# A change to a kernel

A Trainium2 kernel in Tile for eight cores. Each change is traced through the code before it is run; then its result is given, and at the end why.

## The inputs

From the reference program:

~~~python
kernel_name = 'mk_xattn_ffn_d1_seqx_r4_bf0003'
~~~

The reference program's inputs, by name, type and shape, before any split over the cores:

~~~text
x: bfloat16 [32, 112, 256]
ctx_768: bfloat16 [32, 375, 192]
L0_xattn_Wq: bfloat16 [256, 512]
L0_xattn_Wk: bfloat16 [192, 512]
L0_xattn_Wv: bfloat16 [192, 512]
L0_xattn_Wout: bfloat16 [512, 256]
L0_xattn_bout: bfloat16 [256]
L0_ffn_Wr: bfloat16 [256, 8]
L0_ffn_rb: bfloat16 [8]
L0_ffn_W1: bfloat16 [8, 256, 512]
L0_ffn_W2: bfloat16 [8, 512, 256]
L0_ffn_W3: bfloat16 [8, 256, 512]
L0_ffn_Ws1: bfloat16 [256, 512]
L0_ffn_Ws2: bfloat16 [512, 256]
L0_ffn_Ws3: bfloat16 [256, 512]
~~~

## The kernel

This version passes the check below.

~~~python
import concourse.bass as bass
import concourse.tile as tile
from concourse import mybir
from concourse import replica_groups as rg
from concourse import dve_ops
from concourse.masks import make_identity, make_upper_triangular
BF = mybir.dt.bfloat16
F32 = mybir.dt.float32
HF = mybir.dt.float16
ACT = mybir.ActivationFunctionType
ALU = mybir.AluOpType
AX = mybir.AxisListType
NB, T, D, S, C, H, DH = 4, 112, 256, 375, 192, 8, 64
J = 125
TOK = NB * T
E, HID = 8, 512
HT = 2 * T
BIG = 3.0e38
NMIN = 32
ETS = mybir.EngineType
GENG = [ETS.PE, ETS.Activation, ETS.DVE, ETS.Pool]
SHARD = ("core_a", "core_b", "hbm")
def input_shard_spec():
    return {"x": (SHARD, None, None), "ctx_768": (SHARD, None, None)}
def kernel(tc, ins, outs):
    nc = tc.nc
    x_in, ctx_in = ins["x"], ins["ctx_768"]
    out = outs[0]
    with tc.sbuf_pool(name="const", bufs=1) as cp, tc.sbuf_pool(name="work", bufs=3) as wp:
        x = cp.tile([T, NB, D], BF, name="x")
        ctx = cp.tile([J, NB, 3, C], BF, name="ctx")
        wq = cp.tile([128, 2, 512], BF, name="wq")
        wk = cp.tile([96, 2, 512], BF, name="wk")
        wv = cp.tile([96, 2, 512], BF, name="wv")
        wo = cp.tile([128, 4, D], BF, name="wo")
        cr = ctx_in[:, :, :].rearrange("b (p r) c -> p b r c", r=3)
        nc.sync.dma_start(out=ctx[:, 0:1], in_=cr[:, 0:1])
        nc.scalar.dma_start(out=x[:], in_=x_in[:, :, :].rearrange("b t d -> t b d"))
        nc.sync.dma_start(out=wk[:], in_=ins["L0_xattn_Wk"][:, :].rearrange("(k p) n -> p k n", p=96))
        nc.scalar.dma_start(out=wq[:], in_=ins["L0_xattn_Wq"][:, :].rearrange("(k p) n -> p k n", p=128))
        nc.sync.dma_start(out=wv[:], in_=ins["L0_xattn_Wv"][:, :].rearrange("(k p) n -> p k n", p=96))
        nc.sync.dma_start(out=ctx[:, 1:4], in_=cr[:, 1:4])
        bout = cp.tile([T, D], BF, name="bout")
        rb = cp.tile([T, E], BF, name="rb")
        wr = cp.tile([128, 2, E], BF, name="wr")
        nc.sync.dma_start(out=bout[:], in_=ins["L0_xattn_bout"][:].unsqueeze(0).to_broadcast([T, D]))
        nc.sync.dma_start(out=rb[:], in_=ins["L0_ffn_rb"][:].unsqueeze(0).to_broadcast([T, E]))
        nc.sync.dma_start(out=wr[:], in_=ins["L0_ffn_Wr"][:, :].rearrange("(k p) n -> p k n", p=128))
        nc.sync.dma_start(out=wo[:], in_=ins["L0_xattn_Wout"][:, :].rearrange("(k p) n -> p k n", p=128))
        ident = cp.tile([128, 128], BF, name="ident")
        w1 = cp.tile([128, 9, 2, HID], BF, name="w1")
        w3 = cp.tile([128, 9, 2, HID], BF, name="w3")
        w2 = cp.tile([128, 9, 4, D], BF, name="w2")
        nc.sync.dma_start(out=w1[:, 8], in_=ins["L0_ffn_Ws1"][:, :].rearrange("(k p) n -> p k n", p=128))
        nc.sync.dma_start(out=w3[:, 8], in_=ins["L0_ffn_Ws3"][:, :].rearrange("(k p) n -> p k n", p=128))
        nc.sync.dma_start(out=w2[:, 8], in_=ins["L0_ffn_Ws2"][:, :].rearrange("(k p) n -> p k n", p=128))
        for e in range(E):
            nc.sync.dma_start(out=w1[:, e], in_=ins["L0_ffn_W1"][e, :, :].rearrange("(k p) n -> p k n", p=128))
            nc.sync.dma_start(out=w3[:, e], in_=ins["L0_ffn_W3"][e, :, :].rearrange("(k p) n -> p k n", p=128))
            nc.sync.dma_start(out=w2[:, e], in_=ins["L0_ffn_W2"][e, :, :].rearrange("(k p) n -> p k n", p=128))
        idh = cp.tile([128, 128], HF, name="idh")
        mhalf = cp.tile([T, NB], F32, name="mhalf")
        qT = cp.tile([128, 4, TOK], HF, name="qT")
        kT = cp.tile([128, 4, NB, S], HF, name="kT")
        v = cp.tile([J, NB, 3, H, DH + 1], HF, name="v")
        ctxT = cp.tile([96, NB, 2, 3, J], BF, name="ctxT")
        xb = cp.tile([T, NB, D], F32, name="xb")
        oT = cp.tile([128, NB, 4, T], HF, name="oT")
        x1 = cp.tile([T, NB, D], F32, name="x1")
        xnT = cp.tile([128, 2, TOK], HF, name="xnT")
        x2T = cp.tile([128, 2, TOK], HF, name="x2T")
        mv = cp.tile([T, 2, NB, 2], F32, name="mv")
        rz = cp.tile([T, NB, 2, 4], F32, name="rz")
        rs = cp.tile([T, 2, NB], F32, name="rs")
        def ln_stats(src, i, b):
            st = wp.tile([T, 6], F32, name="bnst")
            nc.vector.bn_stats(out=st[:], in_=src)
            nc.vector.bn_aggr(out=mv[:, i, b, :], in_=st[:])
        def ln_rstd(i, lo, hi):
            nc.vector.tensor_scalar(out=rs[:, i, lo:hi], in0=mv[:, i, lo:hi, 1], scalar1=1e-5, scalar2=None, op0=ALU.add)
            nc.gpsimd.tensor_tensor(out=rs[:, i, lo:hi], in0=rs[:, i, lo:hi], in1=mhalf[:, 0:hi - lo], op=ALU.pow)
        def ln_apply(dst, src, i, b):
            nc.vector.tensor_scalar(out=dst, in0=src, scalar1=mv[:, i, b, 0:1], scalar2=rs[:, i, b:b + 1], op0=ALU.subtract, op1=ALU.mult)
        xn = cp.tile([T, NB, D], HF, name="xn")
        x2 = cp.tile([128, NB, D], HF, name="x2")
        yT = [cp.tile([128, 2, 704], BF, name=f"yT{i}") for i in range(2)]
        mine = cp.tile([T, NB, D], BF, name="mine")
        every = cp.tile([T, NB, 8, D], BF, name="every")
        orr = out[:, :, :].rearrange("(r b) t d -> t b r d", r=8)
        zz = cp.tile([128, 512], BF, name="zz")
        lt = cp.tile([T, T], BF, name="lt")
        ones = cp.tile([T, 128], BF, name="ones")
        iota1 = cp.tile([128, 256], BF, name="iota1")
        iota8 = cp.tile([T, E], F32, name="iota8")
        slots = cp.tile([T, 2 * HT], HF, name="slots")
        exs = [cp.tile([J, 3, 2, 4, 128], BF, name=f"ex{i}") for i in range(2)]
        class Half:
            pass
        ybuf = [cp.tile([128, 2, 256], BF, name=f"ye{i}") for i in range(5)]
        hs = []
        for i in range(2):
            q = Half()
            q.i, q.b0, q.t0 = i, 2 * i, i * HT
            q.rkm = cp.tile([128, 2, E], F32, name=f"rkm{i}")
            q.ns, q.offv = {}, {}
            q.sp = [nc.tensor.shape_register(i * E + e) for e in range(E)]
            q.sa = [nc.scalar.shape_register(i * E + e) for e in range(E)]
            q.sv = [nc.vector.shape_register(i * E + e) for e in range(E)]
            q.sw = [nc.vector.shape_register(16 + i * E + e) for e in range(E)]
            hs.append(q)
        A, B = hs
        with tc.psum_pool(name="ps", bufs=4) as pp:
            def consts():
                for t in exs:
                    nc.gpsimd.memset(t[:, :, :, :, T:128], 0.0)
                nc.gpsimd.memset(v[:, :, :, :, DH:DH + 1], 1.0)
                nc.gpsimd.tensor_tensor(out=xb[:], in0=x[:], in1=bout[:].unsqueeze(1).to_broadcast([T, NB, D]), op=ALU.add)
                nc.gpsimd.memset(x2[96:128], 0.0)
                nc.gpsimd.memset(ones[:], 1.0)
                make_upper_triangular(nc, lt[:], val=1.0, diag=False)
                nc.gpsimd.iota(iota1[:], pattern=[[1, 256]], base=1, channel_multiplier=0, allow_small_or_imprecise_dtypes=True)
                nc.gpsimd.iota(iota8[:], pattern=[[1, E]], base=0, channel_multiplier=0, allow_small_or_imprecise_dtypes=True)
                nc.gpsimd.iota(slots[:], pattern=[[1, 2 * HT]], base=0, channel_multiplier=0, allow_small_or_imprecise_dtypes=True)
                for q in hs:
                    nc.gpsimd.memset(q.rkm[:], 0.0)
                for t in ybuf:
                    nc.gpsimd.memset(t[:], 0.0)
            def load_ctx(b, eng="v"):
                pt = pp.tile([96, 2, 3, 128], BF, name="mm")
                for r in range(3):
                    for k in range(2):
                        nc.tensor.transpose(pt[:, k, r, 0:J], ctx[:, b, r, k * 96:(k + 1) * 96], ident[:J, :J])
                (nc.scalar.copy if eng == "a" else nc.vector.tensor_copy)(out=ctxT[:, b], in_=pt[:, :, :, 0:J])
            def kproj(b, m, eng):
                pk = pp.tile([128, S], F32, name="mm")
                for k in range(2):
                    nc.tensor.matmul(pk[:], wk[:, k, m * 128:(m + 1) * 128], ctxT[:, b, k].rearrange("p r j -> p (r j)"), start=k == 0, stop=k == 1)
                if eng == "a":
                    nc.scalar.copy(out=kT[:, m, b, :], in_=pk[:])
                else:
                    nc.vector.tensor_copy(out=kT[:, m, b, :], in_=pk[:])
            def vproj(b, r, eng):
                pv = pp.tile([J, 512], F32, name="mm")
                for k in range(2):
                    nc.tensor.matmul(pv[:], ctxT[:, b, k, r, :], wv[:, k, :], start=k == 0, stop=k == 1)
                src = pv[:].rearrange("p (h d) -> p h d", h=H)
                if eng == "a":
                    nc.scalar.copy(out=v[:, b, r, :, 0:DH], in_=src)
                else:
                    nc.vector.tensor_copy(out=v[:, b, r, :, 0:DH], in_=src)
            def qtrans(h):
                pt = pp.tile([128, 2, HT], HF, name="mm")
                for b in range(2):
                    for k in range(2):
                        nc.tensor.transpose(pt[:, k, b * T:(b + 1) * T], xn[:, 2 * h + b, k * 128:(k + 1) * 128], idh[:T, :T])
                nc.vector.tensor_copy(out=xnT[:, :, h * HT:(h + 1) * HT], in_=pt[:])
            def qproj(h, m, eng):
                hs_ = slice(h * HT, (h + 1) * HT)
                pq = pp.tile([128, HT], F32, name="mm")
                for k in range(2):
                    nc.tensor.matmul(pq[:], wq[:, k, m * 128:(m + 1) * 128], xnT[:, k, hs_], start=k == 0, stop=k == 1)
                (nc.scalar.copy if eng == "a" else nc.vector.tensor_copy)(out=qT[:, m, hs_], in_=pq[:])
            def scores(b, r):
                ex = exs[b % 2]
                if 1:
                    s = pp.tile([J, 2, 512], F32, name="s", bufs=2)
                    for m in range(4):
                        for g in range(2):
                            nc.tensor.matmul(s[:, g, m * T:(m + 1) * T], kT[g * 64:(g + 1) * 64, m, b, r * J:(r + 1) * J],
                                             qT[g * 64:(g + 1) * 64, m, b * T:(b + 1) * T], start=True, stop=True)
                    nc.scalar.activation(out=ex[:, r, :, :, 0:T], in_=s[:, :, 0:4 * T].rearrange("p g (m t) -> p g m t", m=4), func=ACT.Exp, scale=0.125)
            def av(b):
                ex = exs[b % 2]
                pos_[b] = []
                for g in range(2):
                    po = pp.tile([128, 4, 128], F32, name="mm")
                    for m in range(4):
                        for r in range(3):
                            nc.tensor.matmul(po[:, m, 0:DH + 1], ex[:, r, g, m, :], v[:, b, r, 2 * m + g, :], start=r == 0, stop=r == 2)
                    pos_[b].append(po)
            def norm(b):
                o = wp.tile([T, 4, 2, DH], HF, name="o", bufs=2)
                for g, po in enumerate(pos_[b]):
                    nc.vector.reciprocal(out=rz[:, b, g], in_=po[0:T, :, DH])
                for g, po in enumerate(pos_[b]):
                    nc.vector.tensor_tensor(out=o[:, :, g], in0=po[0:T, :, 0:DH], in1=rz[:, b, g].unsqueeze(2).to_broadcast([T, 4, DH]), op=ALU.mult)
                os_[b] = o
            def otrans(b, eng="v"):
                pt = pp.tile([128, 4, T], HF, name="mm")
                for m in range(4):
                    nc.tensor.transpose(pt[:, m, :], os_[b][:, m].rearrange("p g d -> p (g d)"), idh[:T, :T])
                (nc.scalar.copy if eng == "a" else nc.vector.tensor_copy)(out=oT[:, b], in_=pt[:])
            os_, pos_ = {}, {}
            def oproj(b):
                px = pp.tile([T, D], F32, name="mm")
                for m in range(4):
                    nc.tensor.matmul(px[:], oT[:, b, m, :], wo[:, m, :], start=m == 0, stop=m == 3)
                nc.vector.tensor_tensor(out=x1[:, b, :], in0=px[:], in1=xb[:, b, :], op=ALU.add)
            def stats2(b, fill=iter(())):
                st = wp.tile([T, 6], F32, name="bnst")
                nc.vector.bn_stats(out=st[:], in_=x1[:, b, :])
                next(fill, None)
                nc.vector.bn_aggr(out=mv[:, 1, b, :], in_=st[:])
                next(fill, None)
                ln_rstd(1, b, b + 1)
                for _ in fill:
                    pass
            def ln2(b):
                ln_apply(x2[0:T, b, :], x1[:, b, :], 1, b)
            def x2t(b, eng="v"):
                pt = pp.tile([128, 2, T], HF, name="mm")
                for k in range(2):
                    nc.tensor.transpose(pt[:, k, :], x2[0:T, b, k * 128:(k + 1) * 128], idh[:T, :T])
                (nc.scalar.copy if eng == "a" else nc.vector.tensor_copy)(out=x2T[:, :, b * T:(b + 1) * T], in_=pt[:])
            def ptile(shape, dt=F32):
                return pp.tile(shape, dt, name="mm")
            def safe1(q):
                z = rz[:, q.b0:q.b0 + 2].rearrange("p b g m -> p (b g m)")
                q.cok = wp.tile([T, 2, 16], BF, name="cok", bufs=1)
                nc.gpsimd.tensor_scalar(out=q.cok[:, 0], in0=z, scalar1=1e-30, scalar2=None, op0=ALU.is_ge)
                nc.gpsimd.tensor_scalar(out=q.cok[:, 1], in0=z, scalar1=1e20, scalar2=None, op0=ALU.is_le)
            def safe2(q):
                pc = ptile([1, 32])
                nc.tensor.matmul(pc[:], ones[:, 0:1], q.cok[:].rearrange("p k z -> p (k z)"), start=True, stop=True)
                q.cnt = wp.tile([1, 1], mybir.dt.int32, name="cnt")
                with nc.allow_low_precision(reason="a count up to 3584"):
                    nc.vector.tensor_reduce(out=q.cnt[:], in_=pc[:], axis=AX.X, op=ALU.add)
            def guard(q):
                _, vals = nc.values_load_multi_w_load_instructions(q.cnt[:], engines=GENG, min_val=0, max_val=32 * T,
                                                                   skip_runtime_bounds_check_because="a sum of 32 x 112 zeros and ones")
                with tc.If(vals[0] < 32 * T, preferred_fallthrough_block=False):
                    for b in (q.b0, q.b0 + 1):
                        exact(b)
                    if q.i:
                        w = wp.tile([1, 1], F32, name="f")
                        nc.scalar.activation(out=w[:], in_=x1[0:1, 0, 0:1], func=ACT.Silu)
            def exact(b):
                p, pn = (mine[:, 2 * i:2 * i + 2, :].rearrange("p b d -> p (b d)")[:, 0:S] for i in range(2))
                pT = yT[1][0:J, 0, 0:3 * T].rearrange("p (r t) -> p r t", r=3)
                of = yT[1][:, 1, 0:4 * T].rearrange("p (m t) -> p m t", m=4)
                for m in range(4):
                    for g in range(2):
                        gs = slice(g * 64, (g + 1) * 64)
                        ps = ptile([T, S])
                        nc.tensor.matmul(ps[:], qT[gs, m, b * T:(b + 1) * T], kT[gs, m, b, :], start=True, stop=True)
                        f = wp.tile([T, 4], F32, name="f")
                        nc.vector.tensor_reduce(out=f[:, 0:1], in_=ps[:], axis=AX.X, op=ALU.max)
                        nc.vector.tensor_scalar(out=f[:, 1:2], in0=f[:, 0:1], scalar1=-0.125, scalar2=None, op0=ALU.mult)
                        nc.scalar.activation(out=p, in_=ps[:], func=ACT.Exp, bias=f[:, 1:2], scale=0.125, accum_out=f[:, 2:3])
                        nc.vector.reciprocal(out=f[:, 3:4], in_=f[:, 2:3])
                        nc.vector.tensor_scalar(out=pn, in0=p, scalar1=f[:, 3:4], scalar2=None, op0=ALU.mult)
                        pt = ptile([J, 3, T], BF)
                        for r in range(3):
                            nc.tensor.transpose(pt[:, r], pn[:, r * J:(r + 1) * J], ident[:T, :T])
                        nc.scalar.copy(out=pT, in_=pt[:])
                        po = ptile([64, T])
                        for r in range(3):
                            nc.tensor.matmul(po[:], v[:, b, r, 2 * m + g, 0:DH], pT[:, r], start=r == 0, stop=r == 2)
                        nc.scalar.copy(out=of[gs, m], in_=po[:])
                px = ptile([T, D])
                for m in range(4):
                    nc.tensor.matmul(px[:], of[:, m], wo[:, m, :], start=m == 0, stop=m == 3)
                nc.vector.tensor_tensor(out=x1[:, b, :], in0=px[:], in1=xb[:, b, :], op=ALU.add)
                stats2(b)
                ln2(b)
                x2t(b)
            def route1(q):
                q.pl = ptile([T, 2, E])
                for b in range(2):
                    for k in range(2):
                        nc.tensor.matmul(q.pl[:, b, :], x2T[:, k, q.t0 + b * T:q.t0 + (b + 1) * T], wr[:, k, :], start=k == 0, stop=k == 1)
                sel = wp.tile([T, 2, E], F32, name="sel")
                lg = wp.tile([T, 2, E], F32, name="lg", bufs=1)
                yield
                nc.vector.scalar_tensor_tensor(out=sel[:], in0=q.pl[:], scalar=0.0625, in1=rb[:].unsqueeze(1).to_broadcast([T, 2, E]), op0=ALU.mult, op1=ALU.add)
                yield
                nc.scalar.copy(out=lg[:], in_=q.pl[:])
                mx = wp.tile([T, 2, 8], F32, name="mx")
                ix = wp.tile([T, 2, 8], mybir.dt.uint32, name="ix")
                yield
                for b in range(2):
                    nc.vector.max(out=mx[:, b], in_=sel[:, b])
                yield
                for b in range(2):
                    nc.vector.max_index(out=ix[:, b], in_max=mx[:, b], in_values=sel[:, b])
                yield
                idx = wp.tile([T, 2, 2], F32, name="idx")
                nc.vector.tensor_copy(out=idx[:].rearrange("p k b -> p b k"), in_=ix[:, :, 0:2])
                yield
                G = wp.tile([T, 2, 4, E], BF, name="G")
                q.G = G
                i8 = iota8[:].unsqueeze(1).to_broadcast([T, 4, E])
                ib = idx[:].rearrange("p k b -> p (k b)").unsqueeze(2).to_broadcast([T, 4, E])
                nc.vector.tensor_tensor(out=G[:, 0], in0=i8, in1=ib, op=ALU.is_equal)
                nc.vector.tensor_tensor(out=G[:, 1], in0=i8, in1=ib, op=ALU.is_gt)
                yield
                q.M = wp.tile([T, 2, 2, E], BF, name="M")
                nc.vector.tensor_tensor(out=q.M[:], in0=G[:, :, 0:2], in1=G[:, :, 2:4], op=ALU.add)
                df = wp.tile([T, 2, E], F32, name="df")
                t2 = wp.tile([T, 2, E], F32, name="t2")
                dl = q.dl = wp.tile([T, 2], F32, name="dl")
                nc.vector.tensor_tensor(out=df[:], in0=G[:, 0, 0:2], in1=G[:, 0, 2:4], op=ALU.subtract)
                yield
                nc.vector.tensor_tensor(out=t2[:], in0=df[:], in1=lg[:], op=ALU.mult)
                yield
                nc.vector.tensor_reduce(out=dl[:], in_=t2[:], axis=AX.X, op=ALU.add)
            def route2(q):
                M = q.M
                rk = ptile([128, 4, 2 * E])
                q.rk = rk
                cn = rk[:, 2, :].rearrange("p (s e) -> p s e", s=2)
                for b in range(2):
                    nc.tensor.matmul(cn, ones[:], M[:, :, b, :], start=b == 0, stop=b == 1)
                nc.tensor.matmul(rk[0:T, 0, 0:E], lt[:], M[:, 0, 0, :], start=True, stop=True)
                nc.tensor.matmul(rk[0:T, 0, E:2 * E], lt[:], M[:, 0, 1, :], start=True, stop=False)
                nc.tensor.matmul(rk[0:T, 0, E:2 * E], ones[:, 0:T], M[:, 0, 0, :], start=False, stop=True)
                yield
                ci = wp.tile([1, 2, E], mybir.dt.int32, name="ci")
                nc.vector.tensor_scalar(out=ci[:, 0], in0=rk[0:1, 2, 0:E], scalar1=float(NMIN), scalar2=None, op0=ALU.max)
                nc.vector.tensor_copy(out=ci[:, 1], in_=rk[0:1, 2, E:2 * E])
                q.ci = ci
                yield
                nc.vector.scalar_tensor_tensor(out=q.rkm[0:T], in0=rk[0:T, 0, :].rearrange("p (b e) -> p b e", b=2), scalar=1.0, in1=M[:, 0], op0=ALU.add, op1=ALU.mult)
                q.pos = wp.tile([T, 2, E], F32, name="pos")
                offc = wp.tile([T, E], F32, name="offc")
                nc.vector.tensor_copy(out=offc[:], in_=rk[0:T, 2, E:2 * E])
                yield
                nc.vector.tensor_tensor(out=q.pos[:], in0=rk[0:T, 0, :].rearrange("p (b e) -> p b e", b=2), in1=offc[:].unsqueeze(1).to_broadcast([T, 2, E]), op=ALU.add)
            def route3(q):
                th = wp.tile([T, 2], F32, name="th")
                nc.scalar.activation(out=th[:], in_=q.dl[:], func=ACT.Tanh, scale=0.03125)
                q.w = wp.tile([T, 2, 2], F32, name="w")
                for k, sg in ((0, 1.0), (1, -1.0)):
                    nc.gpsimd.tensor_scalar(out=q.w[:, k], in0=th[:], scalar1=sg, scalar2=1.0, op0=ALU.mult, op1=ALU.add)
            def late_regs(q):
                _, v4 = nc.values_load_multi_w_load_instructions(q.ci[:, 1, 4:8], engines=[ETS.DVE], min_val=0, max_val=2 * HT,
                                                                 skip_runtime_bounds_check_because="a prefix sum of counts of 448 slots")
                q.offv = {4 + i: v4[i] for i in range(1, 4)}
            def regs(q, engs):
                why = "a count of tokens, at least NMIN, or a prefix sum of counts of 448 slots"
                for e in engs:
                    if e == ETS.Pool:
                        _, q.off = nc.values_load_multi_w_load_instructions(q.ci[:, 1], engines=[e], min_val=0, max_val=2 * HT, skip_runtime_bounds_check_because=why)
                    else:
                        _, q.ns[e] = nc.values_load_multi_w_load_instructions(q.ci[:, 0], engines=[e], min_val=NMIN, max_val=HT, skip_runtime_bounds_check_because=why)
            def shapes(q, h, engs):
                r = slice(h, h + 4)
                for e in engs:
                    ns = q.ns[e][r]
                    if e == ETS.PE:
                        nc.tensor.move_shape(q.sp[r], [[(1, n)] for n in ns])
                    elif e == ETS.DVE:
                        nc.vector.move_shape(q.sv[r], [[(1, n)] for n in ns])
                        nc.vector.move_shape(q.sw[r], [[(1, n), (256, 2)] for n in ns])
                    else:
                        nc.scalar.move_shape(q.sa[r], [[(1, n), (256, 2)] for n in ns])
            def places(q):
                pk = wp.tile([T, 2, 2, E], F32, name="pk")
                nc.vector.tensor_tensor(out=pk[:], in0=q.G[:, 0].rearrange("p (k b) e -> p k b e", k=2),
                                        in1=q.pos[:].unsqueeze(1).to_broadcast([T, 2, 2, E]), op=ALU.mult)
                pkr = wp.tile([T, 2, 2], F32, name="pkr")
                nc.vector.tensor_reduce(out=pkr[:].rearrange("p k b -> p (k b)"), in_=pk[:].rearrange("p k b e -> p (k b) e"), axis=AX.X, op=ALU.add)
                yield
                oh = wp.tile([T, 2, 2, 2 * HT], HF, name="oh", bufs=2)
                q.PT = wp.tile([T, 4, HT], HF, name="PT", bufs=2)
                for b in range(2):
                    for k in range(2):
                        nc.vector.tensor_scalar(out=oh[:, b, k], in0=slots[:], scalar1=pkr[:, k, b:b + 1], scalar2=q.w[:, k, b:b + 1], op0=ALU.is_equal, op1=ALU.mult)
                        yield
                for h in range(2):
                    pr = ptile([T, 2, HT])
                    for c in range(2):
                        for b in range(2):
                            for k in range(2):
                                nc.tensor.matmul(pr[:, c, b * T:(b + 1) * T], oh[:, b, k, (2 * h + c) * T:(2 * h + c + 1) * T], idh[0:T, 0:T], start=k == 0, stop=k == 1)
                    (nc.vector.tensor_copy if q.i else nc.scalar.copy)(out=q.PT[:, 2 * h:2 * h + 2], in_=pr[:, :, :])
                    yield
            def shared_up(q, pr, defer=False, pool=False):
                if pr == 0:
                    q.hTs = wp.tile([128, 4, 256], BF, name="hTs", bufs=2)
                hT = q.hTs
                if 1:
                    pt = pp.tile([128, 2, 2, 256], F32, name="s", bufs=2)
                    for i, w in ((0, w3), (1, w1)):
                        for j in range(2):
                            m = pr * 2 + j
                            for k in range(2):
                                nc.tensor.matmul(pt[:, i, j, 0:HT], w[:, 8, k, m * 128:(m + 1) * 128], x2T[:, k, q.t0:q.t0 + HT], start=k == 0, stop=k == 1)
                    sl = wp.tile([128, 2, 256], BF, name="sl")
                    nc.scalar.activation(out=sl[:, :, 0:HT], in_=pt[:, 0, :, 0:HT], func=ACT.Silu)
                    if pool:
                        up_ = yT[q.i][:].bitcast(F32)
                        nc.scalar.copy(out=up_[:, :, 0:HT], in_=pt[:, 1, :, 0:HT])
                        nc.gpsimd.tensor_tensor(out=hT[:, pr * 2:pr * 2 + 2, 0:HT], in0=up_[:, :, 0:HT], in1=sl[:, :, 0:HT], op=ALU.mult)
                        return
                    mul = lambda: nc.vector.tensor_tensor(out=hT[:, pr * 2:pr * 2 + 2, 0:HT], in0=pt[:, 1, :, 0:HT], in1=sl[:, :, 0:HT], op=ALU.mult)
                    return mul if defer else mul()
            def shared_down(q, b):
                hT = q.hTs
                if 1:
                    py = ptile([T, D])
                    for m in range(4):
                        nc.tensor.matmul(py[:], hT[:, m, b * T:(b + 1) * T], w2[:, 8, m, :], start=m == 0, stop=m == 3)
                    nc.vector.tensor_tensor(out=x1[:, q.b0 + b, :], in0=py[:], in1=x1[:, q.b0 + b, :], op=ALU.add)
            st = {}
            def pick(q, e):
                sv = q.sv[e]
                P = wp.tile([128, 2, 256], BF, name="P", bufs=4)
                st[q.i, e] = P
                for b in range(2):
                    nc.vector.tensor_scalar(out=P[:, b, 0:HT].shape_from_register(sv), in0=iota1[:, 0:HT].shape_from_register(sv),
                                            scalar1=q.rkm[:, b, e:e + 1], scalar2=None, op0=ALU.is_equal)
            def gather(q, e):
                sp, sa = q.sp[e], q.sa[e]
                P = st[q.i, e]
                g = ptile([128, 2, 256])
                for c in range(2):
                    for b in range(2):
                        nc.tensor.matmul(g[:, c, 0:HT].shape_from_register(sp), x2[:, q.b0 + b, c * 128:(c + 1) * 128], P[:, b, 0:HT].shape_from_register(sp),
                                         start=b == 0, stop=b == 1)
                xg = wp.tile([128, 2, 256], BF, name="xg", bufs=5)
                nc.scalar.activation(out=xg[:, :, 0:HT].shape_from_register(sa), in_=g[:, :, 0:HT].shape_from_register(sa), func=ACT.Copy)
                st[q.i, e] = [xg, None]
            def up(q, e, pr):
                sp, sa, sw = q.sp[e], q.sa[e], q.sw[e]
                xg = st[q.i, e][0]
                if pr == 0:
                    st[q.i, e][1] = wp.tile([128, 4, 256], BF, name="hT", bufs=4)
                hT = st[q.i, e][1]
                pt = pp.tile([128, 2, 2, 256], F32, name="s", bufs=2)
                for i, w in ((0, w3), (1, w1)):
                    for j in range(2):
                        m = pr * 2 + j
                        for k in range(2):
                            nc.tensor.matmul(pt[:, i, j, 0:HT].shape_from_register(sp), w[:, e, k, m * 128:(m + 1) * 128],
                                             xg[:, k, 0:HT].shape_from_register(sp), start=k == 0, stop=k == 1)
                sl = wp.tile([128, 2, 256], BF, name="sl")
                nc.scalar.activation(out=sl[:, :, 0:HT].shape_from_register(sa), in_=pt[:, 0, :, 0:HT].shape_from_register(sa), func=ACT.Silu)
                nc.vector.custom_op(dve_ops.TENSOR_MUL_SAT, out=hT[:, pr * 2:pr * 2 + 2, 0:HT].shape_from_register(sw), in0=pt[:, 1, :, 0:HT].shape_from_register(sw),
                                    in1=sl[:, :, 0:HT].shape_from_register(sw), s0=BIG, s1=-BIG)
            def down(q, e):
                sp, sv = q.sp[e], q.sv[e]
                xg, hT = st.pop((q.i, e))
                y = ptile([128, 2, 256])
                for c in range(2):
                    for m in range(4):
                        nc.tensor.matmul(y[:, c, 0:HT].shape_from_register(sp), w2[:, e, m, c * 128:(c + 1) * 128], hT[:, m, 0:HT].shape_from_register(sp),
                                         start=m == 0, stop=m == 3)
                ye = ybuf[(q.i * E + e) % len(ybuf)]
                if q.i and e < 5:
                    nc.vector.tensor_copy(out=ye[:, :, 0:HT].shape_from_register(q.sw[e]), in_=y[:, :, 0:HT].shape_from_register(q.sw[e]))
                else:
                    nc.scalar.activation(out=ye[:, :, 0:HT].shape_from_register(q.sa[e]), in_=y[:, :, 0:HT].shape_from_register(q.sa[e]), func=ACT.Copy)
                if e in q.offv:
                    nc.vector.tensor_copy(out=yT[q.i][:, :, bass.ds(q.offv[e], HT)], in_=ye[:, :, 0:HT])
                else:
                    nc.gpsimd.tensor_copy(out=yT[q.i][:, :, bass.ds(q.off[e], HT)], in_=ye[:, :, 0:HT])
            def combine(q, cc):
                ys = wp.tile([T, 4, D], BF, name="ys", bufs=1)
                for h in range(2):
                    pt = None if q.i else ptile([T, 2, D], BF)
                    for c in range(2 * h, 2 * h + 2):
                        if q.i:
                            pt = pp.tile([T, 1, D], BF, name="s", bufs=2) if h else ptile([T, 1, D], BF)
                        for k in range(2):
                            nc.tensor.transpose(pt[:, 0 if q.i else c % 2, k * 128:(k + 1) * 128], yT[q.i][:, k, c * T:(c + 1) * T], ident[:])
                        if q.i:
                            (nc.vector.tensor_copy if c % 2 else nc.scalar.copy)(out=ys[:, c], in_=pt[:, 0])
                    if not q.i:
                        (nc.vector.tensor_copy if h else nc.scalar.copy)(out=ys[:, 2 * h:2 * h + 2], in_=pt[:])
                    yield
                for b in range(2):
                    py = ptile([T, D])
                    for c in range(4):
                        nc.tensor.matmul(py[:], q.PT[:, c, b * T:(b + 1) * T], ys[:, c, :], start=c == 0, stop=c == 3)
                    bb = q.b0 + b
                    nc.vector.scalar_tensor_tensor(out=mine[:, bb], in0=py[:], scalar=0.5, in1=x1[:, bb, :], op0=ALU.mult, op1=ALU.add)
                    yield
            def send(cc, bs, queues):
                n = 4
                for arm in tc.SwitchCoreId([ETS.Pool] + list(dict.fromkeys(e for e, _ in queues))):
                    rank = arm.logical % 8
                    pas = [rg.PhysicalAddress.from_phys(rg.logical_to_physical_core_id(arm.logical - rank + r, arm.node_id_4), node_id=arm.node_id_4) for r in range(8)]
                    masks = [rg.get_dma_mask_from_physical(p.phys, pas[0].phys) for p in pas]
                    for b in bs:
                        cc.remote_dma(every[:, b, rank], mine[:, b], remote_sem=cc.sems[2 * b + rank // n], pid=pas[0].pnc, routing_id=pas[0].rid, dma_engine_mask=masks[rank])
                    if rank == 0:
                        for g, (_, queue) in enumerate(queues):
                            for b in bs:
                                rs_ = slice(n * g, n * g + n)
                                cc.wait_inc(cc.sems[2 * b + g], sum(bin(m).count("1") for m in masks[rs_]), acquire=[every[:, b, rs_]])
                                queue.dma_start(out=orr[:, b, rs_], in_=every[:, b, rs_])
            def warm(n, cols=512, tag="mm"):
                pd = pp.tile([128, 512] if tag == "mm" else [128, 1024], F32, name=tag, bufs=4 if tag == "mm" else 2)
                for _ in range(n):
                    nc.tensor.matmul(pd[:, 0:cols], zz[:, 0:128], zz[:, 0:cols], start=True, stop=True)
            def attention():
                make_identity(nc, ident[:])
                nc.gpsimd.memset(mhalf[:], -0.5)
                nc.vector.memset(zz[:], 0.0)
                nc.vector.tensor_copy(out=idh[:], in_=ident[:])
                warm(5)
                load_ctx(0)
                warm(2)
                for b in range(2):
                    ln_stats(x[:, b, :], 0, b)
                ln_rstd(0, 0, 2)
                for m in range(4):
                    kproj(0, m, "a")
                ln_stats(x[:, 2, :], 0, 2)
                for b in range(2):
                    ln_apply(xn[:, b, :], x[:, b, :], 0, b)
                vproj(0, 0, "a")
                qtrans(0)
                ln_stats(x[:, 3, :], 0, 3)
                ln_rstd(0, 2, NB)
                consts()
                vproj(0, 1, "a")
                for m in range(4):
                    qproj(0, m, "a" if m % 2 else "v")
                load_ctx(1)
                scores(0, 0)
                scores(0, 1)
                vproj(0, 2, "v")
                for b in range(2, NB):
                    ln_apply(xn[:, b, :], x[:, b, :], 0, b)
                ra = route1(A)
                def ra1(k):
                    for _ in range(k):
                        next(ra, None)
                for b in range(3):
                    kproj(b + 1, 0, "v")
                    if b == 2:
                        safe2(A)
                    if b:
                        ln2(b - 1)
                    kproj(b + 1, 1, "a")
                    if b == 0:
                        scores(0, 2)
                    kproj(b + 1, 2, "v")
                    if b == 2:
                        av(b)
                        norm(b)
                        x2t(b - 1, "a")
                        kproj(b + 1, 3, "a")
                        guard(A)
                        ra1(2)
                        otrans(b)
                        ra1(1)
                    else:
                        kproj(b + 1, 3, "a")
                    if b == 1:
                        av(b)
                        norm(b)
                        x2t(b - 1, "a")
                    if b < 2:
                        load_ctx(b + 2)
                    if b == 0:
                        qtrans(1)
                        av(0)
                        norm(0)
                    scores(b + 1, 0)
                    scores(b + 1, 1)
                    if b == 0:
                        qproj(1, 0, "v")
                    if b == 1:
                        otrans(b)
                    vproj(b + 1, 0, "v" if b else "a")
                    if b == 2:
                        ra1(3)
                    if b == 0:
                        otrans(b)
                    if b == 1:
                        safe1(A)
                    if b == 0:
                        qproj(1, 1, "v")
                    vproj(b + 1, 1, "a")
                    if b == 2:
                        ra1(2)
                    oproj(b)
                    if b == 0:
                        qproj(1, 2, "v")
                    if b == 2:
                        vproj(b + 1, 2, "a")
                        scores(b + 1, 2)
                        rank = route2(A)
                        next(rank)
                        stats2(b, rank)
                        regs(A, [ETS.DVE, ETS.Pool])
                        shapes(A, 0, [ETS.DVE])
                        A.rest = ra
                    else:
                        stats2(b)
                        vproj(b + 1, 2, "a")
                        scores(b + 1, 2)
                    if b == 0:
                        qproj(1, 3, "v")
            def ffn(cc):
                rb_ = route1(B)
                def rb1(k):
                    for _ in range(k):
                        next(rb_, None)
                tw = wp.tile([1, 1], F32, name="f")
                nc.scalar.activation(out=tw[:], in_=x1[0:1, 0, 0:1], func=ACT.Silu)
                regs(A, [ETS.Activation])
                shapes(A, 0, [ETS.Activation])
                mul0 = shared_up(A, 0, True)
                av(3)
                norm(3)
                shared_up(A, 1, pool=True)
                regs(A, [ETS.PE])
                shapes(A, 0, [ETS.PE])
                pick(A, 0)
                ln2(2)
                otrans(3)
                gather(A, 0)
                x2t(2, "a")
                safe1(B)
                pick(A, 1)
                mul0()
                oproj(3)
                gather(A, 1)
                stats2(3, A.rest)
                pick(A, 2)
                shapes(A, 4, [ETS.DVE, ETS.Activation, ETS.PE])
                items = [(A, 0), (A, 1), (A, 2), (B, -1)] + [(A, e) for e in range(3, E)] + [(B, e) for e in range(E)]
                n = len(items)
                pa, pb, ca, cb = places(A), places(B), combine(A, cc), combine(B, cc)
                def go_up(i, pr):
                    if i < n:
                        q, e = items[i]
                        shared_up(q, pr, pool=pr == 1) if e < 0 else up(q, e, pr)
                def go_pick(i):
                    if i < n and items[i][1] >= 0:
                        pick(*items[i])
                def go_gather(i):
                    if i < n and items[i][1] >= 0:
                        gather(*items[i])
                def go_down(i):
                    if i >= 0:
                        q, e = items[i]
                        if e < 0:
                            shared_down(q, 0)
                        else:
                            down(q, e)
                def nx(g, k=1):
                    return lambda: [next(g, None) for _ in range(k)]
                AL = [ETS.DVE, ETS.Activation, ETS.PE]
                mid = {2: [nx(rb_, 2)]}
                pre = {0: [lambda: shared_down(A, 0), lambda: ln2(3), lambda: safe2(B)], 1: [lambda: x2t(3, "v"), lambda: route3(A)], 2: [nx(rb_, 5)], 3: [nx(rb_, 9)],
                       4: [lambda: [None for _ in route2(B)]], 5: [nx(pa)], 6: [nx(pa)], 7: [nx(pa)], 8: [nx(pa), lambda: shapes(B, 4, AL)], 9: [nx(pa), nx(pb)],
                       10: [nx(pa), nx(pb)], 11: [nx(pa), nx(pb)], 12: [nx(pb)], 13: [nx(pb)], 15: [nx(pb)], 16: [nx(pb)]}
                post = {0: [lambda: shared_down(A, 1)], 1: [lambda: guard(B)],
                        4: [lambda: regs(B, AL + [ETS.Pool]), lambda: route3(B)], 5: [lambda: shapes(B, 0, AL)], 6: [lambda: shared_down(B, 1)],
                        11: [nx(ca)], 12: [nx(ca)], 13: [nx(ca)], 14: [nx(ca, 2), lambda: send(cc, (0, 1), [(ETS.SP, nc.sync)] * 2), lambda: late_regs(B)]}
                def run(table, i):
                    for f in table.get(i, ()):
                        f()
                for i in range(n + 2):
                    go_up(i, 0)
                    go_pick(i + 3)
                    run(mid, i)
                    go_up(i, 1)
                    if i:
                        go_gather(i + 2)
                    run(pre, i)
                    if not i:
                        go_gather(i + 2)
                    go_down(i - 2)
                    run(post, i)
                warm(2)
                for _ in cb:
                    pass
            with tc.collective(replica_groups=[list(range(8))], shared_outs=[every[:]], sems=2 * NB) as cc:
                with tc.manual_schedule(engines={ETS.PE, ETS.Activation, ETS.DVE, ETS.Pool}):
                    attention()
                    ffn(cc)
                send(cc, (2, 3), [(ETS.SP, nc.sync), (ETS.Activation, nc.scalar)])
~~~

## The check

Each version is built for the chip and then run in the instruction-level simulator with its race detector on. The run must end, and the outputs must be finite and agree with the reference within bounds. A version can fail by a data race, a semaphore race, a deadlock, NaN or inf, wrong values, a read of memory that it has not written, or a refusal by the build. The simulator fills memory that was never written with NaN and refuses most reads of bytes that still belong to an earlier tile. Tile gives a tile its slot at its first write; tiles of one tag take their slots in the order in which the code first writes them, while other ready work may be reordered; a deadlock over slots is found when the kernel is built.

## Change 1, to the kernel above

~~~diff
--- before.py
+++ after.py
@@ -30,16 +30,23 @@
         x = cp.tile([T, NB, D], BF, name="x")
         ctx = cp.tile([J, NB, 3, C], BF, name="ctx")
         wq = cp.tile([128, 2, 512], BF, name="wq")
-        wk = cp.tile([96, 2, 512], BF, name="wk")
-        wv = cp.tile([96, 2, 512], BF, name="wv")
+        wk = cp.tile([128, 512], BF, name="wk")
+        wk2 = cp.tile([128, 512], BF, name="wk2")
+        wv = cp.tile([128, 512], BF, name="wv")
+        wv2 = cp.tile([128, 512], BF, name="wv2")
         wo = cp.tile([128, 4, D], BF, name="wo")
         cr = ctx_in[:, :, :].rearrange("b (p r) c -> p b r c", r=3)
         nc.sync.dma_start(out=ctx[:, 0:1], in_=cr[:, 0:1])
-        nc.scalar.dma_start(out=x[:], in_=x_in[:, :, :].rearrange("b t d -> t b d"))
-        nc.sync.dma_start(out=wk[:], in_=ins["L0_xattn_Wk"][:, :].rearrange("(k p) n -> p k n", p=96))
+        xr = x_in[:, :, :].rearrange("b t d -> t b d")
+        nc.scalar.dma_start(out=x[:, 0:2], in_=xr[:, 0:2])
+        nc.sync.dma_start(out=wk[:], in_=ins["L0_xattn_Wk"][0:128, :])
+        nc.scalar.dma_start(out=wk2[0:64], in_=ins["L0_xattn_Wk"][128:C, :])
+        nc.sync.dma_start(out=wv[:], in_=ins["L0_xattn_Wv"][0:128, :])
+        nc.sync.dma_start(out=wv2[0:64], in_=ins["L0_xattn_Wv"][128:C, :])
         nc.scalar.dma_start(out=wq[:], in_=ins["L0_xattn_Wq"][:, :].rearrange("(k p) n -> p k n", p=128))
-        nc.sync.dma_start(out=wv[:], in_=ins["L0_xattn_Wv"][:, :].rearrange("(k p) n -> p k n", p=96))
-        nc.sync.dma_start(out=ctx[:, 1:4], in_=cr[:, 1:4])
+        nc.sync.dma_start(out=ctx[:, 1:2], in_=cr[:, 1:2])
+        nc.scalar.dma_start(out=x[:, 2:4], in_=xr[:, 2:4])
+        nc.sync.dma_start(out=ctx[:, 2:4], in_=cr[:, 2:4])
         bout = cp.tile([T, D], BF, name="bout")
         rb = cp.tile([T, E], BF, name="rb")
         wr = cp.tile([128, 2, E], BF, name="wr")
@@ -63,7 +70,7 @@
         qT = cp.tile([128, 4, TOK], HF, name="qT")
         kT = cp.tile([128, 4, NB, S], HF, name="kT")
         v = cp.tile([J, NB, 3, H, DH + 1], HF, name="v")
-        ctxT = cp.tile([96, NB, 2, 3, J], BF, name="ctxT")
+        ctxT = cp.tile([128, NB, 2, 3, J], BF, name="ctxT")
         xb = cp.tile([T, NB, D], F32, name="xb")
         oT = cp.tile([128, NB, 4, T], HF, name="oT")
         x1 = cp.tile([T, NB, D], F32, name="x1")
@@ -126,28 +133,59 @@
                 for t in ybuf:
                     nc.gpsimd.memset(t[:], 0.0)
             def load_ctx(b, eng="v"):
-                pt = pp.tile([96, 2, 3, 128], BF, name="mm")
+                pt = pp.tile([128, 2, 3, 128], BF, name="mm")
                 for r in range(3):
-                    for k in range(2):
-                        nc.tensor.transpose(pt[:, k, r, 0:J], ctx[:, b, r, k * 96:(k + 1) * 96], ident[:J, :J])
-                (nc.scalar.copy if eng == "a" else nc.vector.tensor_copy)(out=ctxT[:, b], in_=pt[:, :, :, 0:J])
-            def kproj(b, m, eng):
-                pk = pp.tile([128, S], F32, name="mm")
-                for k in range(2):
-                    nc.tensor.matmul(pk[:], wk[:, k, m * 128:(m + 1) * 128], ctxT[:, b, k].rearrange("p r j -> p (r j)"), start=k == 0, stop=k == 1)
-                if eng == "a":
-                    nc.scalar.copy(out=kT[:, m, b, :], in_=pk[:])
+                    nc.tensor.transpose(pt[:, 0, r, 0:J], ctx[:, b, r, 0:128], ident[:J, :J])
+                for r in range(3):
+                    nc.tensor.transpose(pt[:, 1, r, 0:J], ctxd(b)[:, r], ident[:J, :J])
+                evac(eng, ctxT[:, b], pt[:, :, :, 0:J])
+            def evac(eng, out, in_):
+                (nc.scalar.copy if eng == "a" else nc.vector.tensor_copy)(out=out, in_=in_)
+            def ctxd(b):
+                return yT[b % 2][0:J, 0, 0:384].rearrange("p (r c) -> p r c", r=3)
+            def dup_ctx(b, eng):
+                eng.tensor_copy(out=ctxd(b).rearrange("p r (g c) -> p r g c", g=2), in_=ctx[:, b, :, 128:C].unsqueeze(2).to_broadcast([J, 3, 2, 64]))
+            def kbanks(b):
+                banks[b, 0] = [pp.tile([128, S], F32, name="mm") for _ in range(4)]
+            def vbanks(b, tag="mm"):
+                if tag == "mm":
+                    banks[b, 1] = [pp.tile([J, 512], F32, name="mm") for _ in range(4)]
                 else:
-                    nc.vector.tensor_copy(out=kT[:, m, b, :], in_=pk[:])
-            def vproj(b, r, eng):
-                pv = pp.tile([J, 512], F32, name="mm")
-                for k in range(2):
-                    nc.tensor.matmul(pv[:], ctxT[:, b, k, r, :], wv[:, k, :], start=k == 0, stop=k == 1)
-                src = pv[:].rearrange("p (h d) -> p h d", h=H)
-                if eng == "a":
-                    nc.scalar.copy(out=v[:, b, r, :, 0:DH], in_=src)
-                else:
-                    nc.vector.tensor_copy(out=v[:, b, r, :, 0:DH], in_=src)
+                    banks[b, 1] = [t[:, g] for t in [pp.tile([J, 2, 512], F32, name="s", bufs=2) for _ in range(2)] for g in range(2)]
+            def k128(b, m, eng=None):
+                first = eng is None
+                nc.tensor.matmul(banks[b, 0][m][:, 0:S], wk[:, m * 128:(m + 1) * 128], ctxT[:, b, 0].rearrange("p r j -> p (r j)"), start=first, stop=not first)
+                if eng:
+                    evac(eng, kT[:, m, b, :], banks[b, 0][m][:, 0:S])
+            def k64(b, engs=None):
+                first = engs is None
+                for i in range(2):
+                    for g in range(2):
+                        m, gs = 2 * i + g, slice(g * 64, (g + 1) * 64)
+                        nc.tensor.matmul(banks[b, 0][m][:, 0:S], wk2[gs, m * 128:(m + 1) * 128], ctxT[gs, b, 1].rearrange("p r j -> p (r j)"), start=first, stop=not first)
+                    for m in (2 * i, 2 * i + 1):
+                        if engs:
+                            evac(engs[m], kT[:, m, b, :], banks[b, 0][m][:, 0:S])
+            def vpart(i):
+                return (i, 0, 512) if i < 2 else (2, (i - 2) * 256, 256)
+            def vevac(b, i, eng):
+                r, c0, n = vpart(i)
+                evac(eng, v[:, b, r, c0 // DH:(c0 + n) // DH, 0:DH], banks[b, 1][i][:, 0:n].rearrange("p (h d) -> p h d", d=DH))
+            def v128(b, i, eng=None):
+                r, c0, n = vpart(i)
+                first = eng is None
+                nc.tensor.matmul(banks[b, 1][i][:, 0:n], ctxT[:, b, 0, r, :], wv[:, c0:c0 + n], start=first, stop=not first)
+                if eng:
+                    vevac(b, i, eng)
+            def v64(b, engs=None):
+                first = engs is None
+                for i in range(4):
+                    r, c0, n = vpart(i)
+                    gs = slice((i % 2) * 64, (i % 2) * 64 + 64)
+                    nc.tensor.matmul(banks[b, 1][i][:, 0:n], ctxT[gs, b, 1, r, :], wv2[gs, c0:c0 + n], start=first, stop=not first)
+                if engs:
+                    for i in range(4):
+                        vevac(b, i, engs[i])
             def qtrans(h):
                 pt = pp.tile([128, 2, HT], HF, name="mm")
                 for b in range(2):
@@ -190,7 +228,7 @@
                 for m in range(4):
                     nc.tensor.transpose(pt[:, m, :], os_[b][:, m].rearrange("p g d -> p (g d)"), idh[:T, :T])
                 (nc.scalar.copy if eng == "a" else nc.vector.tensor_copy)(out=oT[:, b], in_=pt[:])
-            os_, pos_ = {}, {}
+            os_, pos_, banks = {}, {}, {}
             def oproj(b):
                 px = pp.tile([T, D], F32, name="mm")
                 for m in range(4):
@@ -500,89 +538,90 @@
                 nc.vector.memset(zz[:], 0.0)
                 nc.vector.tensor_copy(out=idh[:], in_=ident[:])
                 warm(5)
+                dup_ctx(0, nc.vector)
                 load_ctx(0)
+                for w in (wk2, wv2):
+                    nc.scalar.copy(out=w[64:128], in_=w[0:64])
                 warm(2)
                 for b in range(2):
                     ln_stats(x[:, b, :], 0, b)
                 ln_rstd(0, 0, 2)
+                dup_ctx(1, nc.gpsimd)
+                kbanks(0)
+                vbanks(0, "s")
                 for m in range(4):
-                    kproj(0, m, "a")
-                ln_stats(x[:, 2, :], 0, 2)
+                    k128(0, m)
+                for i in range(4):
+                    v128(0, i)
                 for b in range(2):
                     ln_apply(xn[:, b, :], x[:, b, :], 0, b)
-                vproj(0, 0, "a")
+                k64(0, "aaaa")
+                v64(0, "avav")
                 qtrans(0)
-                ln_stats(x[:, 3, :], 0, 3)
+                for b in range(2, NB):
+                    ln_stats(x[:, b, :], 0, b)
                 ln_rstd(0, 2, NB)
                 consts()
-                vproj(0, 1, "a")
+                load_ctx(1)
+                for b in range(2, NB):
+                    dup_ctx(b, nc.gpsimd)
                 for m in range(4):
                     qproj(0, m, "a" if m % 2 else "v")
-                load_ctx(1)
                 scores(0, 0)
                 scores(0, 1)
-                vproj(0, 2, "v")
                 for b in range(2, NB):
                     ln_apply(xn[:, b, :], x[:, b, :], 0, b)
                 ra = route1(A)
                 def ra1(k):
                     for _ in range(k):
                         next(ra, None)
+                scores(0, 2)
+                kbanks(1)
+                k64(1)
                 for b in range(3):
-                    kproj(b + 1, 0, "v")
+                    n = b + 1
+                    for m in range(4):
+                        k128(n, m, "va"[m % 2])
+                        if m == 0 and b:
+                            ln2(b - 1)
                     if b == 2:
                         safe2(A)
+                    av(b)
+                    norm(b)
                     if b:
-                        ln2(b - 1)
-                    kproj(b + 1, 1, "a")
-                    if b == 0:
-                        scores(0, 2)
-                    kproj(b + 1, 2, "v")
+                        x2t(b - 1, "a")
                     if b == 2:
-                        av(b)
-                        norm(b)
-                        x2t(b - 1, "a")
-                        kproj(b + 1, 3, "a")
                         guard(A)
                         ra1(2)
                         otrans(b)
                         ra1(1)
-                    else:
-                        kproj(b + 1, 3, "a")
-                    if b == 1:
-                        av(b)
-                        norm(b)
-                        x2t(b - 1, "a")
                     if b < 2:
                         load_ctx(b + 2)
                     if b == 0:
                         qtrans(1)
-                        av(0)
-                        norm(0)
-                    scores(b + 1, 0)
-                    scores(b + 1, 1)
-                    if b == 0:
-                        qproj(1, 0, "v")
-                    if b == 1:
-                        otrans(b)
-                    vproj(b + 1, 0, "v" if b else "a")
+                    scores(n, 0)
+                    scores(n, 1)
+                    vbanks(n)
+                    v64(n)
+                    v128(n, 0, "v")
+                    v128(n, 1, "a")
+                    v128(n, 2, "v")
+                    v128(n, 3, "a")
                     if b == 2:
-                        ra1(3)
-                    if b == 0:
+                        ra1(5)
+                    else:
                         otrans(b)
                     if b == 1:
                         safe1(A)
                     if b == 0:
+                        qproj(1, 0, "v")
                         qproj(1, 1, "v")
-                    vproj(b + 1, 1, "a")
-                    if b == 2:
-                        ra1(2)
                     oproj(b)
                     if b == 0:
                         qproj(1, 2, "v")
+                        qproj(1, 3, "v")
                     if b == 2:
-                        vproj(b + 1, 2, "a")
-                        scores(b + 1, 2)
+                        scores(n, 2)
                         rank = route2(A)
                         next(rank)
                         stats2(b, rank)
@@ -591,10 +630,9 @@
                         A.rest = ra
                     else:
                         stats2(b)
-                        vproj(b + 1, 2, "a")
-                        scores(b + 1, 2)
-                    if b == 0:
-                        qproj(1, 3, "v")
+                        scores(n, 2)
+                        kbanks(n + 1)
+                        k64(n + 1)
             def ffn(cc):
                 rb_ = route1(B)
                 def rb1(k):
~~~

### Trace

1. The diff, in order.
   - Weights: `wk`, `wv` become [128,512], with new `wk2`, `wv2` [128,512]. DMAs are split: x in two pieces, ctx in three, `wk2[0:64]` and `wv2[0:64]` from rows 128..191.
   - `ctxT` grows from 96 to 128 partitions, same free size.
   - `load_ctx` makes one 128-wide transpose and one from `ctxd(b)`, a view into `yT[b % 2]`. `dup_ctx` writes that view.
   - `kproj`/`vproj` are replaced by `kbanks`, `vbanks`, `k128`, `k64`, `v128`, `v64`, `vevac`, which hold four open PSUM tiles (tag "mm", or two two-bank tiles of tag "s").
   - `attention()` is reordered. `banks` joins `os_, pos_`.

2. Space. `wk` was 2·512·2 = 2048 B per partition; `wk` plus `wk2` is 1024+1024. The same holds for `wv`. `ctxT` keeps its bytes per partition. PSUM: `[128, S]` F32 is 1500 B, `[J, 512]` is 2048 B and `[128,2,3,128]` BF is 1536 B, one bank each; `[J,2,512]` F32 is two banks. Four "mm" plus two double "s" make 8 banks, as before.

3. Are the new operands written before they are read? `wk2[0:64]` comes by DMA, and `nc.scalar.copy(out=w[64:128], in_=w[0:64])` fills the upper half before `k64(0)` and `v64(0)`. Both halves start at 0 or 64, and `exact` already builds such a shift (`of[gs, m]` from `po[:]`). For `ctxd(b)`, 3·2·64 = 384 columns are written over J rows and `[:, r]` reads 128 of them; nothing is unwritten. The broadcast source is [J,3,1,64] widened to [J,3,2,64], so shapes match.

4. Does the transpose give the duplicate? Columns 0..63 and 64..127 of `ctxd(b)[:, r]` both hold channels 128..191, so partitions 0..63 and 64..127 of `ctxT[:, b, 1]` are equal. J = 125 is odd, and the Trainium skill's PSUM page says a 2-byte transpose pairs the last slot with a zero half-word; that lands at column 125 of a 128-wide row, and `pt[:, :, :, 0:J]` leaves it out.

5. Does `yT` collide with its other users? `dup_ctx(0)` precedes `load_ctx(0)`; `dup_ctx(2)` rewrites `yT[0]` after it. `dup_ctx(1)` precedes `load_ctx(1)`, and `dup_ctx(3)` follows. The tiles carry these write-after-read orders. `exact` uses `yT[1]` inside `guard(A)` at b = 2, while `load_ctx(3)` was emitted at b = 1. `shared_up(A, 1, pool=True)` uses `yT[0]` in `ffn`, after `load_ctx(2)`. All are tracked accesses to one tile.

6. Accumulation flags. At b = 0, `k128(0, m)` has `eng` None: start=True, stop=False; `k64(0, "aaaa")` gives start=False, stop=True. For n ≥ 1, `k64(n)` starts and `k128(n, m, eng)` stops and evacuates. The v pair mirrors this. Each open group has its own bank: m = 0..3, and for v the pieces (0,0,512), (1,0,512), (2,0,256), (2,256,256). No `start` clears another group's bits. Contraction is 128+64 = 192, with one 64-row half used once per output, so nothing is counted twice.

7. Could two row tiles write one bank at once? `k64` sends m=0 on rows 0..63 to bank 0, m=1 on rows 64..127 to bank 1, m=2 to bank 2, m=3 to bank 3. `v64` puts i=0,1,2,3 on alternate halves into four banks. Concurrent halves never share a bank. The same bank is then written by the full 128-row matmul, whose rows include the half's; the TensorE page of the Trainium skill states that matmuls start and complete in program order. The pair on one bank also has others between them (bank 0: m = 1, 2, 3, then `k128(n, 0)`). How the race detector treats a half against a full tile is not printed, so some doubt stays here.

8. Slots of "mm", first trips. `warm`, `load_ctx(0)`, `warm`, then four k tiles at `k128(0, 0..3)`. Between these and `k64(0, "aaaa")` only "s" tiles are first written (`v128(0, i)`), so PE does not ask for a fifth "mm" slot while four are open. `qtrans(0)` then waits on ACT's evacuation, already emitted. `scores(0, 0)` waits on the v tile's evacuations, "a" for i=0 and "v" for i=1, also emitted before it.

9. Slots, loop. `k64(1)` takes four after the `qproj` tiles are evacuated, and the loop opens at once with `k128(1, m, ...)`. At b = 0: po, po, `load_ctx(2)`, `qtrans(1)`, then v64's four; po was freed by `norm(0)`. `v128(1, 0..3)` follows with nothing between. The tail `k64(2)` is followed directly by `k128(2, m)`; b = 1 repeats it with `k64(3)`. At b = 2, `safe2(A)` takes its tile after all four `k128(3, m)` evacuations. `q.pl` is opened at `ra1(2)` and freed by the `lg` copy at `ra1(1)`, before `v64(3)`. No `kbanks(4)` is issued, since that call sits in the `else`. No wait points to a later instruction on its own engine.

10. Cross-engine order. Pool runs pow, `dup_ctx(1)`, pow, `consts`, `dup_ctx(2)`, `dup_ctx(3)`. `dup_ctx(3)` waits for `load_ctx(1)` on PE, which waits for `dup_ctx(1)`, earlier on Pool. DVE's `ln_apply` of xn for batches 0 and 1 waits for the first pow, which lies ahead of everything slow on Pool. No cycle.

11. Data order in the loop. `av(b)` reads `v[:, b]`, finished in the previous trip, and `exs[b % 2]`, whose third part comes from `scores(0, 2)` or `scores(n, 2)`. `scores(n, 0)` follows `k128(n, 3)`. `k64(n + 1)` reads `ctxT[n + 1]`, evacuated by `load_ctx(b + 2)` in the same trip. qT for b = 2 and 3 is made at b = 0 and read from b = 1. `x2t(1)` precedes `ra1(2)`.

12. Route counts. The old calls 2+1+3+2 = 8; the new 2+1+5 = 8. The eighth `next` creates `q.M`, and `route2(A)` comes afterwards. `safe1(A)` at b = 1 follows `norm(1)`, so `rz` for batches 0 and 1 is present. At `guard(A)` every "mm" and "s" tile opened so far already has its last reader emitted.

13. Evacuation ranges. i=2 writes heads 0..3 and i=3 heads 4..7 of r=2; i=0 and 1 write heads 0..7 of r=0 and r=1. All of `v` outside the ones column is covered, and `consts` writes that column before `av(0)`.

14. Weighing. No step yields a certain fault. The riskiest access is the half-row `k64` into a bank that a full-row `k128` also accumulates; it is closed by `m, gs = 2 * i + g, slice(g * 64, (g + 1) * 64)`, which keeps concurrent halves in separate banks, together with matmul program order. Next is the four-bank hold, closed because `k64(n + 1)` is followed directly by the next trip's `k128`. The forecast is a pass, with the residual risk a race report on row tiles.

Verdict before the run: it passes the check (chance of passing: 80 in 100).

### Result

The version passed the check.

## Why change 1 passed

A near version deadlocked:

~~~text
concourse.bass_interp.DeadlockException: Deadlock detected!
Tile mm_631 (needed by I-632, InstMatmult from kernel.py::266) is waiting for a slot of tag 'mm' (without tag= or offset=, a tile's tag is its name) of pool 'ps' (bufs=4); all of that tag's slots are held by mm_623, mm_624, mm_625, mm_626.
If the tiles on a line above must be live at the same time, raise bufs= for their tag or give some of them another tag.
Core 0, ins I-634, InstTensorReduce from kernel.py::269 deadlocked waiting for instruction I-632, InstMatmult from kernel.py::266 to complete in instruction I-634
[cut]
~~~

From that version to this one (the hunks that bear on the fault; 5 others are left out):

~~~diff
--- before.py
+++ after.py
@@ -581,10 +581,10 @@
                 for b in range(3):
                     n = b + 1
-                    if b == 2:
-                        safe2(A)
                     for m in range(4):
                         k128(n, m, "va"[m % 2])
                         if m == 0 and b:
                             ln2(b - 1)
+                    if b == 2:
+                        safe2(A)
                     av(b)
                     norm(b)
~~~

The tightest point is the hold of all four `mm` slots across the loop edge. At the end of trip b = 1, `kbanks(n + 1)` and `k64(n + 1)` open four k groups for batch 3. Each slot is freed only by the `evac` inside `k128(n, m, "va"[m % 2])` at the start of trip b = 2, so no other `mm` tile may be first written on PE in between.

`safe2` first writes such a tile: `pc = ptile([1, 32])`. In the passing version `if b == 2:` / `safe2(A)` stands after the m loop, when all four evacuations have been emitted.

The near version put it before the loop. The message says that mm_631, needed by the matmul I-632, waits while mm_623 to mm_626 hold all the slots of `bufs=4`, and that the `InstTensorReduce` I-634 waits for I-632. A matmul feeding a reduction is the pair in `safe2`, and the four holders are likely the banks of `k64(3)`. The `k128(3, m)` that would free them comes later on PE.

The deciding rule is in the code and the message: a fifth tile of a four-slot tag cannot be written before a holder's last reader, and that reader depends on PE work written later, which `tc.manual_schedule` keeps behind the fifth tile's write. The build stopped, so nothing of the near version reached a chip.

The trace in hindsight. The forecast was right. Step 9 decided it: it walks the `mm` slots, notes that `k64(n + 1)` is followed directly by the next trip's `k128`, and places `safe2(A)` "after all four `k128(3, m)` evacuations". That is the one placement that separates this version from the deadlock.

Recounted: eight `next` calls (2+1+5) reach `q.M`; four `mm` banks plus two double `s` tiles make 8; 128+64 = 192 rows.

The doubt in step 7, how the detector treats a half-row matmul and a full-row one on the same bank, is settled for the simulator, which raised no report. On a chip it is not run.

To carry over. When a change leaves accumulation tiles open across a loop edge until all slots of their tag are held, check that nothing issued before the closing matmuls and their evacuations first writes another tile of that tag, small helper tiles such as the one in `safe2` included.
